# A change to a kernel

A Trainium2 kernel in raw Bass. Each change is traced through the code before it is run; then its result is given, and at the end why.

## The inputs

From the reference program:

~~~python
kernel_name = 'mk_conv_attn_hybrid_d4_conv_nchw96_3a7fa9'
~~~

The reference program's inputs, by name, type and shape:

~~~text
x: float32 [64, 96, 28, 28]
L0_conv_r_w1: float32 [24, 96]
L0_conv_r_b1: float32 [24]
L0_conv_r_w2: float32 [4, 24]
L0_conv_r_b2: float32 [4]
L0_conv_exp_w: float32 [576, 96]
L0_conv_bn1_g: float32 [576]
L0_conv_bn1_b: float32 [576]
L0_conv_bn1_m: float32 [576]
L0_conv_bn1_v: float32 [576]
L0_conv_dw_w: float32 [4, 576, 5, 5]
L0_conv_bn2_g: float32 [576]
L0_conv_bn2_b: float32 [576]
L0_conv_bn2_m: float32 [576]
L0_conv_bn2_v: float32 [576]
L0_conv_se_w1: float32 [24, 576]
L0_conv_se_b1: float32 [24]
L0_conv_se_w2: float32 [576, 24]
L0_conv_se_b2: float32 [576]
L0_conv_pw_w: float32 [4, 96, 576]
L0_conv_bn3_g: float32 [96]
L0_conv_bn3_b: float32 [96]
L0_conv_bn3_m: float32 [96]
L0_conv_bn3_v: float32 [96]
L1_conv_W_in: float32 [96, 384]
L1_conv_b_in: float32 [384]
L1_conv_w_dw: float32 [192, 1, 3, 3]
L1_conv_b_dw: float32 [192]
L1_conv_A_log: float32 [768, 16]
L1_conv_Dp: float32 [768]
L1_conv_W_x: float32 [768, 38]
L1_conv_W_delta: float32 [6, 768]
L1_conv_b_delta: float32 [768]
L1_conv_ln_g: float32 [192]
L1_conv_ln_b: float32 [192]
L1_conv_W_out: float32 [192, 96]
L2_attn_w1: float32 [192, 96]
L2_attn_bn1_gamma: float32 [192]
L2_attn_bn1_beta: float32 [192]
L2_attn_bn1_mean: float32 [192]
L2_attn_bn1_var: float32 [192]
L2_attn_r: float32 [192, 192]
L2_attn_i: float32 [192, 192]
L2_attn_rb: float32 [192]
L2_attn_ib: float32 [192]
L2_attn_w2: float32 [96, 192]
L2_attn_bn2_gamma: float32 [96]
L2_attn_bn2_beta: float32 [96]
L2_attn_bn2_mean: float32 [96]
L2_attn_bn2_var: float32 [96]
L2_ffn_W1: float32 [384, 96]
L2_ffn_b1: float32 [384]
L2_ffn_W2: float32 [96, 384]
L2_ffn_b2: float32 [96]
L3_attn_Wqkv: float32 [96, 288]
L3_attn_bqkv: float32 [288]
L3_attn_Wff: float32 [96, 96]
L3_attn_bff: float32 [96]
L3_ffn_W1: float32 [384, 96]
L3_ffn_b1: float32 [384]
L3_ffn_W2: float32 [96, 384]
L3_ffn_b2: float32 [96]
~~~

## The kernel

This version passes the check below. Parts that the changes do not touch are left out, as marked.

~~~python
import concourse.bass as bass
from concourse import mybir
from contextlib import ExitStack
F32 = mybir.dt.float32
F16 = mybir.dt.float16
F8 = mybir.dt.float8e5
ALU = mybir.AluOpType
ACT = mybir.ActivationFunctionType
C = 96
HW = 28
L = HW * HW
HALF = L // 2
E = 4
HID = 6 * C
T0 = 6
G = 4
GC = C // G
KT = 5
KP = KT * GC
TAPS = T0 * KT * G
M0 = HID // 64
RHID = 24
D2 = 192
NS = 16
S3 = D2 // 64
IMAGES = M0 + S3
DR = 6
NK = 6
DECAYS = 2
PRODS = 2
STATES = 4
BSLOTS = 4
SLOTS = 2
PAIRS = [(s, m, r) for s in range(S3) for m in range(NS // 2) for r in range(2)]
NP = len(PAIRS)
NU = 2 * NP
TURNS = NP // 2
GROUP = NP // S3
HH = 192
FT = 99
FQ = 4
FN = FQ * FT
HFF = 384
PW = 32
PIX = PW * PW
HROWS = 14 * PW
SETUP_LINKS = 51
LEAD_LINKS = 4
TAIL_LINKS = 2
DVE_LINKS = LEAD_LINKS + TAIL_LINKS
TK = 112
NT = L // TK
class Signal:
    def __init__(self, sem, per, first=0):
        self.sem, self.per, self.first = sem, per, first
    def at(self, i, count=None):
        return i * self.per + self.first + (self.per if count is None else count)
def later(i):
    return not (isinstance(i, int) and i == 0)
END = 1000
LOG_EXP = "natural_log_exp_and_others"
MIXER_AT, FFN_AT, ATTN_AT = 12, (58, 84), 70
def slot(k):
    return 2 * k - 0.9
NEAR = 2
SECOND = 1.2
CONVS = (("expand", 0), ("expand", 1), ("expand", 2), ("expand", 3), ("conv", 0, 0), ("conv", 0, 1), ("conv", 1, 0), ("expand", 4), ("conv", 1, 1),
         ("conv", 2, 0), ("expand", 5), ("conv", 2, 1), ("expand", 6), ("conv", 3, 0), ("expand", 7), ("conv", 3, 1), ("expand", 8),
         ("conv", 4, 0), ("conv", 4, 1), ("conv", 5, 0), ("conv", 5, 1))
CONV_SLOTS = (1, 2, 3, 4, 6, 7, 9, 10, 11, 13, 14, 15, 16, 17, 18, 19, 20, 21, 23, 24, 26)
HEAD = {name: slot(k) for name, k in zip(CONVS, CONV_SLOTS)}
HEAD.update({("hidden",): 53.1, ("gate",): 55.1, ("point", 0): 58.1, ("point", 1): 60.3, ("group",): 63.1,
             ("proj", 0): 67.1, ("proj", 1): 69.1, ("proj", 2): 71.1, ("conv3", 0): 73.1, ("conv3", 1): 75.1, ("conv3", 2): 77.1,
             ("dbl",): 81.1, ("delta", 0, 0): 84.3, ("delta", 0, 1): 85.1, ("delta", 1, 0): 87.1, ("delta", 1, 1): 89.1,
             ("mix", 0): 91.1, ("mix", 1): 93.1})
FAR = {("delta", m, h): slot(k) + SECOND * h for m, k in ((2, 8), (3, 12), (4, 22), (5, 25)) for h in range(2)}
AT = {**HEAD, **FAR}
READ_AT = {name: at + (2.4 if name[0] in ("conv", "conv3", "mix") else 1.8) for name, at in HEAD.items()}
READ_AT.update({("hidden",): 54.5, ("gate",): 56.5, ("dbl",): 83.9, ("delta", 0, 0): 86.0, ("delta", 0, 1): 87.0, ("delta", 1, 0): 89.0, ("delta", 1, 1): 91.0})
READ_AT.update({("delta", m, h): AT["delta", m, 0] + (1.4, 1.8)[h] for m in range(NEAR, NK) for h in range(2)})
LOG_AT = {0: (87.6, 88.6, 91.0), 1: (91.6, 92.6, 94.0)}
LOG_AT.update({m: (AT["delta", m, 0] + 3.4, AT["delta", m, 0] + 5.4, AT["delta", m, 0] + 6.9) for m in range(NEAR, NK)})
KERNEL_AT = ((3, 5), (7, 9), (17, 19), (25, 27), (33, 35), (41, 43))
def in_order(places):
    return {name: n for n, name in enumerate(sorted(places, key=places.get))}
FIRST, LOOP, LAST = 0, 1, 2
ORDER = [in_order({("first mix", 0): -2.0, ("first mix", 1): -1.0, **HEAD}), in_order(AT), in_order(FAR)]
def rounds_before(span):
    stage, p = span
    return 0 if stage == FIRST else len(ORDER[FIRST]) + p * len(ORDER[LOOP])
def bank(span, *name):
    return rounds_before(span) + ORDER[span[0]][name] + 1
def go_on(steps, at):
    while steps and min(s.at for s in steps) <= at:
        min(steps, key=lambda s: s.at).next()
class Beside:
    def __init__(self, steps):
        self.steps, self.at = steps, -END
        self.next()
    def next(self):
        self.at = next(self.steps, END + 1)
class Chain:
    def __init__(self, eng, sem, per):
        self.eng, self.sem, self.per, self.at, self.base = eng, sem, per, 0, 0
    def link(self, ins, alone=None):
        self.at += 1
        ins.then_inc(self.sem, 1)
        value = self.base + self.at
        self.eng.wait_ge(self.sem, value)
        if alone is not None:
            alone()
def build(nc, NB, A):
    ctx = ExitStack()
    with ctx:
        def sb(name, shape, dt=F32):
            return ctx.enter_context(nc.sbuf_tensor(name, shape, dt))
        def ps(name, cols):
            return ctx.enter_context(nc.psum_tensor(name, [128, cols], F32))
        def sig(name, per=1, first=0):
            return Signal(ctx.enter_context(nc.semaphore(name)), per, first)
        Y = ps("scan_sum", 512)
        S = ps("state_sum", 1024)
        DP = ps("decay_even", 1024)
        TT = ps("pair", 1024)
        P = ps("bank", 512)
        T = [TT[:, 0:512], TT[:, 512:1024]]
# ... lines 127 to 232 left out
        bc_dram = nc.dram_tensor("bc_rows", [NB, 1 + 2 * NS, L], F32).ap()
        x1_dram = nc.dram_tensor("x1_kept", [NB, C, L], F32).ap()
        hid_dram = nc.dram_tensor("expanded_images", [HID, PIX], F32).ap()
        xx_dram = nc.dram_tensor("conv_in_images", [D2, PIX], F32).ap()
# ... lines 237 to 253 left out
        even_r, odd_r = sig("even_decay", NP), sig("odd_decay", NP)
        drive_r, state_r, folded, prod_r, summed = (sig("drive_ready", NU), sig("state_ready", NU), sig("states_folded", NP),
                                                    sig("prod_ready", NP), sig("summed", NP))
        y_r, xs_r = sig("y_ready", S3), sig("xn_again")
# ... lines 258 to 276 left out
        def param(dst, src):
            loads.append((dst, src))
        def bc(ap, p):
            return ap.partition_broadcast(p)
# ... lines 281 to 305 left out
        PARAMS = 16 * len(loads)
        xg = A["x"].rearrange("b c l -> c b l")
        PG = min(4, NB)
# ... lines 309 to 314 left out
        def decay_of(j):
            return decay[:, j // 2 % DECAYS, :] if j % 2 else DP[:, 0:L]
        def u_of(m):
            return xc[m // 2][:, :] if m % 2 == 0 else xc[m // 2][:, ::-1]
        def rows_in(t, h):
            return rep_in[t % 2][h], 16 * KT * (t // 2 + 1)
        def rows3_in(s):
            return rep3_in[s % 2], 96 * (s // 2 + 1)
        def image_out(c):
            return image_st[c % 2], 32 * (c // 2 + 1)
        def sample_of(t, i):
            return t[i, :, :] if isinstance(i, int) else t[bass.ds(i, 1), :, :].rearrange("b c l -> (b c) l")
        @block.sync
        def _(sp):
            def alone():
                sp.sem_inc(sp_go.sem, 1)
# ... lines 331 to 344 left out
            def load_x(i):
                src = sample_of(A["x"], i)
                if later(i):
                    sp.wait_ge(x1_st.sem, x1_st.at(i, 0))
                sp.dma_start(xin[:, :], src).then_inc(x_in.sem, 16)
            def load_x1(i):
                src = sample_of(x1_dram, i)
                if later(i):
                    sp.wait_ge(x2_r.sem, x2_r.at(i, 0))
                else:
                    sp.wait_ge(x1_st.sem, x1_st.at(0))
                sp.dma_start(x1[:, :], src).then_inc(x1_in.sem, 16)
            def row(i, n, p):
                t = bc_dram[i, 1 + n, :] if isinstance(i, int) else bc_dram[bass.ds(i, 1), 1 + n, :].rearrange("b l -> (b l)")
                return t.partition_broadcast(p)
            def load_b(b, src):
                sp.dma_start(Bb[:, b % BSLOTS, :], src).then_inc(b_ld[b % BSLOTS].sem, 16)
            def pair_rows(i, q):
                return [row(i, NS + 2 * (q % (NS // 2)) + e, 64) for e in range(2)]
            def load_c(q, pair):
                for e, src in enumerate(pair):
                    sp.dma_start(Cb[64 * e:64 * e + 64, q % SLOTS, :], src).then_inc(c_ld[q % SLOTS].sem, 16)
            def inputs(i, ahead):
                yield 0.0
                if ahead:
                    load_x(i + 1)
                yield 20.0
                load_x1(i)
            def b_rows(i, ahead):
                for b in range(BSLOTS, 2 * TURNS + (BSLOTS if ahead else 0)):
                    q, e = divmod(b - BSLOTS, 2)
                    yield 4 * q + 1.9 + 0.8 * e
                    src = row(i if b < 2 * TURNS else i + 1, b % NS, 128)
                    if b == 2 * TURNS:
                        sp.wait_ge(bc_st.sem, bc_st.at(i + 1))
                        alone()
                    sp.wait_ge(drive_r.sem, drive_r.at(i, 4 * q + 2 + e + 1))
                    load_b(b, src)
            def c_rows(i, ahead):
                for q in range(1, TURNS + (1 if ahead else 0)):
                    yield 4 * q - 2.4 if q > 1 else 2.0
                    pair = pair_rows(i if q < TURNS else i + 1, q)
                    if q > 1:
                        sp.wait_ge(prod_r.sem, prod_r.at(i, 2 * q - 2))
                    elif later(i):
                        sp.wait_ge(prod_r.sem, prod_r.at(i, 0))
                    load_c(q, pair)
            def images(i, span):
                for c in range(IMAGES):
                    name = ("expand", c) if c < M0 else ("proj", c - M0)
                    t, row0 = (hid_dram, 64 * c) if c < M0 else (xx_dram, 64 * (c - M0))
                    yield READ_AT[name] + 0.5
                    sp.wait_ge(bank_read.sem, bank(span, *name))
                    for h in range(2):
                        sp.dma_start(t[row0:row0 + 64, 2 * PW + HROWS * h:2 * PW + HROWS * h + HROWS],
                                     image[64 * h:64 * h + 64, c % 2, :]).then_inc(image_st[c % 2].sem, 16)
            def shifted(i, span, h):
                for t in range(T0):
# ... lines 403 to 407 left out
                    for c in range(first, last + 1):
                        stored, count = image_out(c)
                        sp.wait_ge(stored.sem, stored.at(i, count))
                        alone()
                    if t == 0 and not later(i):
                        sp.wait_ge(s_border.sem, 16 * 2 * IMAGES)
                    loaded, _ = rows_in(t, h)
# ... lines 415 to 417 left out
            def shifted3(i, span):
                for s in range(S3):
                    yield max(READ_AT["proj", s] + 2.0, AT["conv3", s - 2] + 1.6 if s >= 2 else 0.0)
                    sp.wait_ge(bank_filled.sem, bank(span, "conv", T0 - 1, s) if s < 2 else bank(span, "conv3", s - 2))
                    alone()
                    stored, count = image_out(M0 + s)
                    sp.wait_ge(stored.sem, stored.at(i, count))
                    loaded, _ = rows3_in(s)
                    for h in range(2):
                        for dy in range(3):
                            src = xx_dram[64 * s:64 * s + 64, PW * (14 * h + 1 + dy):PW * (14 * h + 1 + dy) + HROWS].rearrange("(g c) l -> c g l", g=2)
                            sp.dma_start(rep[32 * dy:32 * dy + 32, s % 2, 2 * h:2 * h + 2, :], src).then_inc(loaded.sem, 16)
            def experts(span):
                yield AT["point", 1] + 3.0
                sp.wait_ge(bank_filled.sem, bank(span, "point", 1))
                sp.dma_start(pww, A["pww"]).then_inc(stack_in.sem, 16)
                yield AT["proj", 2] + 2.0
                sp.wait_ge(bank_filled.sem, bank(span, "proj", 2))
                sp.dma_start(dww, A["dww"]).then_inc(stack_in.sem, 16)
            def lead(i, span):
                return [Beside(images(i, span)), Beside(shifted(i, span, 0)), Beside(shifted(i, span, 1)), Beside(shifted3(i, span)),
                        Beside(experts(span))]
            def period(i, ahead):
                loaders = [Beside(inputs(i, ahead)), Beside(b_rows(i, ahead)), Beside(c_rows(i, ahead))]
                go_on(loaders + (lead(i + 1, (LOOP, i)) if ahead else []), END)
            def store(i):
                sp.wait_ge(o_r.sem, o_r.at(i))
                sp.dma_start(sample_of(A["out"], i), t2[:, :]).then_inc(out_st.sem, 16)
            sp.wait_ge(s_prep.sem, 2)
            load_x(0)
            go_on(lead(0, (FIRST, 0)), END)
            sp.wait_ge(bc_st.sem, bc_st.at(0))
            for b in range(BSLOTS):
# ... lines 451 to 461 left out
        def _(pe):
            def alone():
                pe.sem_inc(pe_go.sem, 1)
            def mm(out, lhsT, rhs, start=True, stop=True):
                return pe.matmul(out, lhsT, rhs, start=start, stop=stop)
# ... lines 467 to 473 left out
            def half(t, h):
                return t[:, h * HALF:(h + 1) * HALF]
            def expand(i, span, c):
                yield AT["expand", c]
                pe.wait_ge(bank_read.sem, bank(span, "expand", c) - 1)
                if c == 0:
                    pe.wait_ge(x_in.sem, x_in.at(i))
                for h in range(2):
                    last = mm(P[64 * h:64 * h + 64, 0:HALF], expT[:, 64 * c:64 * c + 64], half(xin, h))
                last.then_inc(bank_filled.sem, 1)
            def conv(i, span, t, h):
                for dx, wait in enumerate((0.0, 0.3, 0.6, 1.2, 1.5)):
                    yield AT["conv", t, h] + wait
                    if dx == 0:
                        pe.wait_ge(bank_read.sem, bank(span, "conv", t, h) - 1)
                        loaded, count = rows_in(t, h)
                        pe.wait_ge(loaded.sem, loaded.at(i, count))
                        pe.wait_ge(taps_r.sem, taps_r.at(i, 2 * t + 2))
                    for g in range(G):
                        src = rep[0:KP, h, g, :].rearrange("p (y x) -> p y x", x=PW)[:, :, dx:dx + HW]
                        last = mm(P[32 * g:32 * g + 32, 0:HALF], taps[:, t % 2, G * dx + g, :], src, start=dx == 0, stop=dx == KT - 1)
                last.then_inc(bank_filled.sem, 1)
# ... lines 496 to 535 left out
            def pre(i, span):
# ... lines 537 to 565 left out
                last.then_inc(bank_filled.sem, 1)
                yield from steps(i, span, 0, NEAR)
            def steps(i, span, first, end):
                for m in range(first, end):
                    for h in range(2):
                        yield AT["delta", m, h]
                        pe.wait_ge(bank_read.sem, bank(span, "delta", m, h) - 1)
                        mm(P[:, 0:HALF], wdl[64 * h:64 * h + DR, m, :], dbl[64 * h:64 * h + DR, :]).then_inc(bank_filled.sem, 1)
            def scan(i, *between):
                for p in range(NP):
                    pe.wait_ge(state_r.sem, state_r.at(i, 2 * p + 2))
                    if p >= 1 or later(i):
                        pe.wait_ge(prod_r.sem, prod_r.at(i, p))
                    for h in range(2):
                        for e in range(2):
                            j = 2 * p + e
                            last = mm(S[64 * e:64 * e + 64, 512 * h:512 * h + HALF], fold[:, :], half(state[:, j % STATES, :], h))
                    last.then_inc(folded.sem, 1)
                    go_on(between, 2 * p + 2)
                    if p >= 1:
                        summation(i, p - 1)
                    elif later(i):
                        summation(i - 1, NP - 1)
                    go_on(between, 2 * p + 3)
                go_on(between, END)
            def summation(i, p):
                s, m, r = PAIRS[p]
                if p % GROUP == 0:
                    if s >= 1 or later(i):
                        pe.wait_ge(y_r.sem, y_r.at(i, s))
                    pe.wait_ge(xc_in.sem, xc_in.at(i))
# ... lines 597 to 603 left out
            def over_channels(out, t):
                for b in range(S3):
                    last = mm(out[:, 0:HALF], mean192[:, :], t[b], start=b == 0, stop=b == S3 - 1)
                return last
            def gate(i, b):
                for h in range(2):
                    last = mm(T[1][64 * h:64 * h + 64, 0:HALF], winz[:, b, :], xs[:, h * HALF:(h + 1) * HALF])
                last.then_inc(z_mm1.sem, 1)
# ... lines 612 to 642 left out
            def norm(i, at, n, read, counts):
                yield at
                for h in range(2):
                    pe.wait_ge(read.sem, read.at(i, counts[h]))
                    mm(T[h][0:C, 0:HALF], less96[:, :], t2[:, h * HALF:(h + 1) * HALF]).then_inc(lm.sem, 1)
                yield at + 2
                for h in range(2):
                    pe.wait_ge(lq.sem, lq.at(i, 2 * n + h + 1))
                    mm(T[h][0:C, 0:HALF], mean96[:, :], w[1][0:C, h * HALF:(h + 1) * HALF]).then_inc(lv.sem, 1)
# ... lines 652 to 737 left out
                    yield ATTN_AT + 13
                    pe.wait_ge(sm_r.sem, sm_r.at(i, 5))
                    mm(T[h][0:C, 0:HALF], zz[:, :], xa[:, h * HALF:(h + 1) * HALF], stop=False)
                    mm(T[h][0:C, 0:HALF], ident[0:C, 0:C], t2[:, h * HALF:(h + 1) * HALF], start=False).then_inc(a_mm.sem, 1)
            def tail(i):
                yield from post(i)
                yield from mixer(i)
                yield from ffn(i, 0, FFN_AT[0])
                yield from attention(i)
                yield from ffn(i, 1, FFN_AT[1])
            def lead(i, span):
                yield from head(i, span)
                yield from pre(i, span)
            def ahead(i, span):
                return Beside(lead(i, span)), Beside(mix(i + 1, span))
            go_on([Beside(mix(0, (FIRST, 0), True))], END)
            go_on(list(ahead(0, (FIRST, 0))), END)
            scan(0, Beside(steps(0, (LOOP, 0), NEAR, NK)), *ahead(1, (LOOP, 0)))
            with pe.Fori(1, NB - 1) as i:
                scan(i, Beside(tail(i - 1)), Beside(steps(i, (LOOP, i), NEAR, NK)), *ahead(i + 1, (LOOP, i)))
            scan(NB - 1, Beside(tail(NB - 2)), Beside(steps(NB - 1, (LAST, NB - 1), NEAR, NK)))
            summation(NB - 1, NP - 1)
            go_on([Beside(tail(NB - 1))], END)
        def two(t, rows=128):
            return t.rearrange("p (h c) -> p h c", h=2)
        def banks(t, rows=128):
            return t[0:rows, :].rearrange("p (h c) -> p h c", h=2)[:, :, 0:HALF]
        @block.scalar
        def _(act):
            chain = Chain(act, act_s.sem, 1)
            table = [None]
            def exponentials():
                if table[0] != LOG_EXP:
                    act.preload_act_table_set(LOG_EXP)
                table[0] = LOG_EXP
            def ac(out, in_, f, bias=0.0, scale=1.0, **more):
                if f in (ACT.Silu, ACT.Sigmoid, ACT.Sqrt):
                    table[0] = f
                return act.activation(out, in_, f, bias=bias, scale=scale, **more)
            act.wait_ge(s_par.sem, PARAMS)
            act.wait_ge(s_const.sem, 1)
            ac(bn1[:, 3, :], bn1[:, 3, :], ACT.Sqrt, bias=eps[:, 0:1])
            ac(bn2[:, 3, :], bn2[:, 3, :], ACT.Sqrt, bias=eps[:, 0:1])
            ac(bn3[:, 3, :], bn3[:, 3, :], ACT.Sqrt, bias=eps[0:C, 0:1])
            ac(bn5[:, 3, :], bn5[:, 3, :], ACT.Sqrt, bias=eps[0:C, 1:2])
            ac(bnr[:, 3, :], bnr[:, 3, :], ACT.Sqrt, bias=eps[0:C + 1, 1:2])
            ac(alog[:, :, :], alog[:, :, :], ACT.Exp).then_inc(s_prea.sem, 1)
            act.wait_ge(s_prep.sem, 1)
            ac(hdn, P[0:RHID, 0:NB], ACT.Relu, bias=rb1[:, :], scale=1.0 / L).then_inc(s_prea.sem, 1)
            act.wait_ge(s_setup.sem, 2)
            ac(le, lg, ACT.Exp).then_inc(s_prea.sem, 1)
            act.wait_ge(s_setup.sem, 3)
            act.wait_ge(s_cpool.sem, 1)
            def inside(c):
                return image[:, c % 2, :].rearrange("p (y x) -> p y x", x=PW)[:, :, 2:2 + HW]
            def rows_of(t):
                return t[:, 0:HALF].rearrange("p (y x) -> p y x", x=HW)
            def stored(i, c):
                last, count = image_out(c)
                if c >= 2 or later(i):
                    act.wait_ge(last.sem, last.at(i, count - 32))
            def expanded(i, span, c):
                yield READ_AT["expand", c]
                act.wait_ge(bank_filled.sem, bank(span, "expand", c))
                stored(i, c)
                ac(inside(c), rows_of(P), ACT.Silu, bias=bn1[:, 1, c:c + 1], scale=bn1[:, 0, c:c + 1]).then_inc(bank_read.sem, 1)
            def convolved(i, span, t, h):
                yield READ_AT["conv", t, h]
                m = 2 * t + h
                act.wait_ge(bank_filled.sem, bank(span, "conv", t, h))
                ac(dwo[:, m, :], P[:, 0:HALF], ACT.Silu, bias=bn2[:, 1, t:t + 1], scale=bn2[:, 0, t:t + 1],
                   accum_out=ssum[:, m:m + 1]).then_inc(bank_read.sem, 1)
            def shares(i):
                yield AT["mix", 0] - 4
                act.wait_ge(rwc_r.sem, rwc_r.at(i))
                for e in range(E):
                    ac(share[:, e, :], ident[:, :], ACT.Copy, scale=rwc[:, e:e + 1]).then_inc(share_r.sem, 1)
            def mixed(span, first=False):
                names = [("first mix" if first else "mix", n) for n in range(2)]
                yield READ_AT["mix", 0]
                act.wait_ge(bank_filled.sem, bank(span, *names[0]))
                ac(kern[:, :], P[0:KP, 0:TAPS], ACT.Copy)
                ac(pwm[:, 0:288], P[:, TAPS:TAPS + 288], ACT.Copy).then_inc(bank_read.sem, 1)
                yield READ_AT["mix", 1]
                act.wait_ge(bank_filled.sem, bank(span, *names[1]))
                ac(pwm[:, 288:576], P[:, 0:288], ACT.Copy).then_inc(bank_read.sem, 1)
            def head(i, span):
                for name in CONVS:
                    yield from expanded(i, span, name[1]) if name[0] == "expand" else convolved(i, span, *name[1:])
                yield READ_AT["hidden",]
                act.wait_ge(bank_filled.sem, bank(span, "hidden"))
                ac(zse[32:32 + RHID, :], P[32:32 + RHID, 0:1], ACT.Silu, bias=seb1[32:32 + RHID, :], scale=1.0 / L).then_inc(bank_read.sem, 1)
                yield READ_AT["gate",]
                act.wait_ge(bank_filled.sem, bank(span, "gate"))
                ac(sc[:, :], P[:, 0:T0], ACT.Sigmoid).then_inc(bank_read.sem, 1)
                ac(xin[:, :], xin[:, :], ACT.Identity, bias=bn3[:, 1, :]).then_inc(xb_r.sem, 1)
            def pre(i, span):
                yield 66.5
                exponentials()
                act.wait_ge(g_var.sem, g_var.at(i))
                ac(gst[:, 6:7], gst[:, 6:7], ACT.Ln, bias=eps[0:C, 1:2]).then_inc(g_log.sem, 1)
                act.wait_ge(g_log.sem, g_log.at(i))
                ac(gst[:, 6:7], gst[:, 6:7], ACT.Exp, scale=-0.5).then_inc(g_rs.sem, 1)
                act.wait_ge(g_rs.sem, g_rs.at(i))
                ac(gst[:, 7:8], gst[:, 7:8], ACT.Copy, scale=gst[:, 6:7]).then_inc(g_sh.sem, 1)
                act.wait_ge(g_sh.sem, g_sh.at(i))
                ac(xn1, xin[:, :], ACT.Identity, bias=gst[:, 7:8], scale=gst[:, 6:7]).then_inc(xn1_r.sem, 1)
                act.wait_ge(xn1_r.sem, xn1_r.at(i))
                act.dma_start(sample_of(x1_dram, i), xin[:, :]).then_inc(x1_st.sem, 16)
                for s in range(S3):
                    yield READ_AT["proj", s]
                    act.wait_ge(bank_filled.sem, bank(span, "proj", s))
                    stored(i, M0 + s)
                    ac(inside(M0 + s), rows_of(P), ACT.Identity, bias=b_in[:, s:s + 1]).then_inc(bank_read.sem, 1)
                for s in range(S3):
                    yield READ_AT["conv3", s]
                    act.wait_ge(bank_filled.sem, bank(span, "conv3", s))
                    if later(i):
                        act.wait_ge(summed.sem, summed.at(i - 1, GROUP * s + 1))
                    for h in range(2):
                        rows, cols = slice(64 * h, 64 * h + 64), slice(HALF * h, HALF * h + HALF)
                        last = ac(xc[s][rows, cols], P[rows, 0:HALF], ACT.Silu, bias=b3[rows, s:s + 1])
                    last.then_inc(bank_read.sem, 1)
                    act.wait_ge(bank_read.sem, bank(span, "conv3", s))
                    for h in range(2):
                        rows, other, cols = slice(64 * h, 64 * h + 64), slice(64 - 64 * h, 128 - 64 * h), slice(HALF * h, HALF * h + HALF)
                        act.dma_start(xc[s][other, cols], xc[s][rows, cols]).then_inc(xc_in.sem, 16)
                yield READ_AT["dbl",]
                act.wait_ge(bank_filled.sem, bank(span, "dbl"))
                ac(dbl, P[0:64 + DR + 2 * NS, 0:HALF], ACT.Copy).then_inc(bank_read.sem, 1)
                act.wait_ge(bank_read.sem, bank(span, "dbl"))
                for h in range(2):
                    act.dma_start(sample_of(bc_dram[:, 1:, h * HALF:(h + 1) * HALF], i), dbl[64 * h + DR:64 * h + DR + 2 * NS, :]).then_inc(bc_st.sem, 16)
            def positive(i, span, first, end):
                for m in range(first, end):
                    for h in range(2):
                        yield READ_AT["delta", m, h]
                        if h == 0 and m == 0 and later(i):
                            act.wait_ge(drive_r.sem, drive_r.at(i - 1, 2 * GROUP))
                        elif h == 0 and m == NEAR and later(i):
                            act.wait_ge(drive_r.sem, drive_r.at(i, 0))
                        cols = slice(h * HALF, (h + 1) * HALF)
                        act.wait_ge(bank_filled.sem, bank(span, "delta", m, h))
                        ac(delta[:, m, cols], P[:, 0:HALF], ACT.Relu, bias=bdl[:, m:m + 1])
                        ac(du[:, m, cols], P[:, 0:HALF], ACT.Abs, bias=bdl[:, m:m + 1]).then_inc(bank_read.sem, 1)
            def log_exp(i, span, m):
                yield LOG_AT[m][0]
                exponentials()
                act.wait_ge(bank_read.sem, bank(span, "delta", m, 1))
                ac(du[:, m, :], du[:, m, :], ACT.Exp, scale=-1.0).then_inc(dl_e.sem, 1)
            def log_of(i, m):
                yield LOG_AT[m][1]
                exponentials()
                act.wait_ge(dl_e.sem, dl_e.at(i, m + 1))
                ac(du[:, m, :], du[:, m, :], ACT.Ln, bias=eps[:, 3:4]).then_inc(dl_l.sem, 1)
            def logs(i, span):
                yield from log_exp(i, span, 0)
                yield from log_exp(i, span, 1)
                yield from log_of(i, 0)
                yield from log_of(i, 1)
            def far_logs(i, span):
                for m in range(NEAR, NK):
                    yield from log_exp(i, span, m)
                    yield from log_of(i, m)
            def decaying(i, j):
                s, m, r = PAIRS[j // 2]
                k, n = 2 * s + r, 2 * m + j % 2
                exponentials()
                if m == 0:
                    act.wait_ge(dl_r.sem, dl_r.at(i, k + 1))
                back, signal = (2 * DECAYS, odd_r) if j % 2 else (2, even_r)
                if j >= back or later(i):
                    act.wait_ge(state_r.sem, state_r.at(i, j - back + 1))
                ac(decay_of(j), delta[:, k, :], ACT.Exp, scale=alog[:, k, n:n + 1]).then_inc(signal.sem, 1)
            def scan(i, ahead, *between):
                for j in range(2, NU + 2 if ahead else NU, 2):
                    for n in (j + 1, j):
                        if n < NU:
                            decaying(i, n)
                        else:
                            decaying(i + 1, n - NU)
                        go_on(between, j - 2 if n > j else j - 1)
                go_on(between, END)
            def kept(i):
                for s in range(2):
                    yield 2 * GROUP * (s + 1) + 3.5
                    if later(i):
                        act.wait_ge(yc_r.sem, yc_r.at(i - 1))
                    act.wait_ge(summed.sem, summed.at(i, GROUP * (s + 1)))
                    ac(yk[:, s, :], Y[:, 0:HALF], ACT.Copy).then_inc(y_r.sem, 1)
            def post(i):
                yield 0.4
                act.wait_ge(x1_in.sem, x1_in.at(i))
                act.wait_ge(gk_r.sem, gk_r.at(i, 2))
                ac(xs, x1[:, :], ACT.Identity, bias=gk[:, 1:2], scale=gk[:, 0:1]).then_inc(xs_r.sem, 1)
                yield 2.5
                act.wait_ge(summed.sem, summed.at(i))
                ac(y[:, 2, :], Y[:, 0:HALF], ACT.Copy).then_inc(y_r.sem, 1)
                yield from gating(i, 0)
                yield 5.5
                act.wait_ge(yc_r.sem, yc_r.at(i))
                ac(sq, y, ACT.Square).then_inc(sq1_r.sem, 1)
                yield from gating(i, 1)
                yield 6.5
                exponentials()
                act.wait_ge(v1_mm.sem, v1_mm.at(i))
                ac(r192, T[0][:, 0:HALF], ACT.Ln, bias=eps[:, 1:2]).then_inc(ln1_l.sem, 1)
                act.wait_ge(ln1_l.sem, ln1_l.at(i))
                ac(r192, r192, ACT.Exp, scale=-0.5).then_inc(r1_r.sem, 1)
                yield from gating(i, 2)
                yield 11.5
                act.wait_ge(o1_mm.sem, o1_mm.at(i))
                act.wait_ge(out_st.sem, out_st.at(i, 0))
                ac(two(t2[:, :]), banks(TT, C), ACT.Copy).then_inc(x2_r.sem, 1)
            def gating(i, b):
                yield 3.6 + 2 * b
                act.wait_ge(z_mm1.sem, z_mm1.at(i, b + 1))
                ac(sz[:, b, :], T[1][:, 0:HALF], ACT.Silu, bias=b_z[:, b:b + 1]).then_inc(sz_r.sem, 1)
            def norm(i, at, n):
                yield at + 0.5
                cols = [slice(h * HALF, (h + 1) * HALF) for h in range(2)]
                for h in range(2):
                    act.wait_ge(lm.sem, lm.at(i, 2 * n + h + 1))
                    ac(w[0][0:C, cols[h]], T[h][0:C, 0:HALF], ACT.Copy)
                    ac(w[1][0:C, cols[h]], T[h][0:C, 0:HALF], ACT.Square).then_inc(lq.sem, 1)
                yield at + 2.5
                exponentials()
                for h in range(2):
                    act.wait_ge(lv.sem, lv.at(i, 2 * n + h + 1))
                    ac(w[1][0:C, cols[h]], T[h][0:C, 0:HALF], ACT.Ln, bias=eps[0:C, 1:2]).then_inc(ll.sem, 1)
                for h in range(2):
                    act.wait_ge(ll.sem, ll.at(i, 2 * n + h + 1))
                    ac(w[1][0:C, cols[h]], w[1][0:C, cols[h]], ACT.Exp, scale=-0.5).then_inc(lr.sem, 1)
            def mixer(i):
                yield from norm(i, MIXER_AT, 0)
                yield 16.5
                act.wait_ge(ln_r.sem, ln_r.at(i, 1))
                ac(w[2][0:C + 1, 0:1], xa[:, 0:1], ACT.Copy)
                ac(w[2][0:C + 1, 1:FN], xa[:, L - 1:L - FN:-1], ACT.Copy).then_inc(rev_r.sem, 1)
                for p in range(2):
                    yield 18.5 + 2 * p
                    for b in range(2):
                        act.wait_ge(hf_mm.sem, hf_mm.at(i, 2 * p + b + 1))
                        ac(w[3 + b][0:FT, 2 * HH * p:2 * HH * (p + 1)], T[b][0:FT, 0:2 * HH], ACT.Relu).then_inc(hf_r.sem, 1)
                yield 41.5
                act.wait_ge(s_r.sem, s_r.at(i))
                ac(w[4][0:FT, 0:FQ * HH], w[4][0:FT, 0:FQ * HH], ACT.Relu).then_inc(rl_r.sem, 1)
                ac(w[5][0:FT, 0:FQ * HH], w[5][0:FT, 0:FQ * HH], ACT.Relu).then_inc(rl_r.sem, 1)
                yield 43.5
                act.wait_ge(pe_r.sem, pe_r.at(i))
                ac(w[5][0:C, :], t2[:, :], ACT.Identity, bias=bn5[:, 1, :]).then_inc(t2b_r.sem, 1)
                for m in range(2):
# ... lines 990 to 1024 left out
            def tail(i):
                yield from post(i)
                yield from mixer(i)
                yield from ffn(i, 0, FFN_AT[0])
                yield from attention(i)
                yield from ffn(i, 1, FFN_AT[1])
            def lead(i, span):
                yield from head(i, span)
                yield from pre(i, span)
                yield from positive(i, span, 0, NEAR)
            def stacks(i, span):
                yield from shares(i)
                yield from mixed(span)
            def ahead(i, span):
                return Beside(lead(i, span)), Beside(logs(i, span))
            def far(i, span):
                return Beside(kept(i)), Beside(positive(i, span, NEAR, NK)), Beside(far_logs(i, span))
            go_on([Beside(shares(0))], END)
            go_on([Beside(mixed((FIRST, 0), True))], END)
            go_on([*ahead(0, (FIRST, 0)), Beside(stacks(1, (FIRST, 0)))], END)
            decaying(0, 0)
            decaying(0, 1)
            scan(0, True, *far(0, (LOOP, 0)), *ahead(1, (LOOP, 0)), Beside(stacks(2, (LOOP, 0))))
            with act.Fori(1, NB - 1) as i:
                table[0] = None
                scan(i, True, Beside(tail(i - 1)), *far(i, (LOOP, i)), *ahead(i + 1, (LOOP, i)), Beside(stacks(i + 2, (LOOP, i))))
            table[0] = None
            scan(NB - 1, False, Beside(tail(NB - 2)), *far(NB - 1, (LAST, NB - 1)))
            go_on([Beside(tail(NB - 1))], END)
        @block.vector
        def _(v):
            chain = Chain(v, dve_s.sem, DVE_LINKS)
            def alone():
                v.sem_inc(dve_go.sem, 1)
            link = chain.link
            def tt(out, a, b, op):
                return v.tensor_tensor(out, a, b, op)
            def wide(t, q):
                return t[:, :].unsqueeze(1).to_broadcast([FT, q, HH])
# ... lines 1064 to 1095 left out
            def fold_norm(t, rows):
                link(v.reciprocal(t[0:rows, 3, :], t[0:rows, 3, :]))
                link(tt(t[0:rows, 0, :], t[0:rows, 0, :], t[0:rows, 3, :], ALU.mult))
                link(tt(t[0:rows, 2, :], t[0:rows, 2, :], t[0:rows, 0, :], ALU.mult))
                link(tt(t[0:rows, 1, :], t[0:rows, 1, :], t[0:rows, 2, :], ALU.subtract))
# ... lines 1101 to 1120 left out
            def shares(i):
                yield AT["mix", 0] - 6
                v.tensor_copy(rwc[:, :], rw[:, i, :] if isinstance(i, int) else
                              rw[:, bass.ds(i, 1), :].rearrange("p b e -> p (b e)")).then_inc(rwc_r.sem, 1)
# ... lines 1125 to 1141 left out
                v.scalar_tensor_tensor(gst[:, 1:2], gst[:, 4:5], gst[:, 4:5], gst[:, 5:6], ALU.mult, ALU.add).then_inc(g_in.sem, 1)
            def pre(i, span):
                yield 65
                if later(i):
                    v.wait_ge(g_sh.sem, g_sh.at(i, 0))
                v.tensor_copy(gk[:, :], gst[:, 6:8]).then_inc(gk_r.sem, 1)
                v.wait_ge(bank_filled.sem, bank(span, "group"))
                v.tensor_copy(gst[:, 2:4], P[0:C, 0:2]).then_inc(bank_read.sem, 1)
                v.wait_ge(bank_read.sem, bank(span, "group"))
                link(tt(gst[:, 6:7], gst[:, 2:3], gst[:, 2:3], ALU.mult))
                v.tensor_scalar(gst[:, 7:8], gst[:, 2:3], -1.0, None, ALU.mult)
                tt(gst[:, 6:7], gst[:, 3:4], gst[:, 6:7], ALU.subtract).then_inc(g_var.sem, 1)
            def steps(i, first, end):
                for m in range(first, end):
                    yield LOG_AT[m][2]
                    v.wait_ge(dl_l.sem, dl_l.at(i, m + 1))
                    tt(delta[:, m, :], delta[:, m, :], du[:, m, :], ALU.add).then_inc(dl_r.sem, 1)
                    v.wait_ge(xc_in.sem, xc_in.at(i))
                    v.wait_ge(dl_r.sem, dl_r.at(i, m + 1))
                    tt(du[:, m, :], delta[:, m, :], u_of(m), ALU.mult).then_inc(du_r.sem, 1)
            def scan(i, ahead, *between):
                def product(i, p):
                    q = p // 2
                    v.wait_ge(c_ld[q % SLOTS].sem, c_ld[q % SLOTS].at(i, 32 * (q // SLOTS + 1)))
                    v.wait_ge(folded.sem, folded.at(i, p + 1))
                    if p >= PRODS or later(i):
                        v.wait_ge(summed.sem, summed.at(i, p - PRODS + 1))
                    tt(two(prod[:, p % PRODS, :]), banks(S), two(Cb[:, q % SLOTS, :]), ALU.mult).then_inc(prod_r.sem, 1)
                def driving(i, j):
                    s, m, r = PAIRS[j // 2]
                    b = 2 * (j // 4) + j % 2
                    v.wait_ge(b_ld[b % BSLOTS].sem, b_ld[b % BSLOTS].at(i, 16 * (b // BSLOTS + 1)))
                    if m == 0:
                        v.wait_ge(du_r.sem, du_r.at(i, 2 * s + r + 1))
                    if j >= 2 or later(i):
                        v.wait_ge(state_r.sem, state_r.at(i, j - 1))
                    tt(drive[:, j % 2, :], du[:, 2 * s + r, :], Bb[:, b % BSLOTS, :], ALU.mult).then_inc(drive_r.sem, 1)
                def scanning(j):
                    if j % 2 == 0:
                        v.wait_ge(even_r.sem, even_r.at(i, j // 2 + 1))
                    else:
                        v.wait_ge(odd_r.sem, odd_r.at(i, j // 2 + 1))
                    v.wait_ge(drive_r.sem, drive_r.at(i, j + 1))
                    v.tensor_tensor_scan(state[:, j % STATES, :], decay_of(j), drive[:, j % 2, :], 0.0,
                                         ALU.mult, ALU.add).then_inc(state_r.sem, 1)
                if i is None:
                    product(NB - 1, NP - 1)
                    return
                if not later(i):
                    driving(i, 0)
                for p in range(NP):
                    scanning(2 * p)
                    go_on(between, 2 * p)
                    scanning(2 * p + 1)
                    if p < NP - 1:
                        driving(i, 2 * p + 2)
                    elif ahead:
                        driving(i + 1, 0)
                    if p >= 1:
                        product(i, p - 1)
                    elif later(i):
                        product(i - 1, NP - 1)
                    go_on(between, 2 * p + 1)
                go_on(between, END)
            def post(i):
                yield 4
                v.wait_ge(m1_mm.sem, m1_mm.at(i))
                tt(y[:, 2, :], y[:, 2, :], T[0][:, 0:HALF], ALU.subtract)
                tt(y[:, 0:2, :], yk[:, :, :], T[0][:, 0:HALF].unsqueeze(1).to_broadcast([128, 2, HALF]), ALU.subtract).then_inc(yc_r.sem, 1)
                yield 8
                v.wait_ge(r1_r.sem, r1_r.at(i))
                v.wait_ge(yc_r.sem, yc_r.at(i))
                for b in range(S3):
                    v.scalar_tensor_tensor(y[:, b, :], y[:, b, :], ln_g[:, b:b + 1], r192, ALU.mult, ALU.mult).then_inc(yg_r.sem, 1)
                yield 9
                for b in range(S3):
                    v.wait_ge(sz_r.sem, sz_r.at(i, b + 1))
                    v.wait_ge(yg_r.sem, yg_r.at(i, b + 1))
                    v.scalar_tensor_tensor(y[:, b, :], y[:, b, :], ln_b[:, b:b + 1], sz[:, b, :], ALU.add, ALU.mult).then_inc(yn_r.sem, 1)
            def norm(i, at, n, out, **more):
                yield at + 3
                v.wait_ge(lr.sem, lr.at(i, 2 * n + 2))
                alone()
                v.tensor_tensor(out, w[0][0:C, :], w[1][0:C, :], ALU.mult, **more).then_inc(ln_r.sem, 1)
            def mixer(i):
                yield MIXER_AT
                v.wait_ge(x2_r.sem, x2_r.at(i))
                yield from norm(i, MIXER_AT, 0, xa[0:C, :])
                yield 22
                v.wait_ge(hf_r.sem, hf_r.at(i))
                tt(he, f4(3), f4(4), ALU.add).then_inc(fold_r.sem, 1)
                tt(ho, f4(3), f4(4), ALU.subtract).then_inc(fold_r.sem, 1)
                for p in range(2):
                    cols = slice(2 * p, 2 * p + 2)
# ... lines 1236 to 1304 left out
            def f4(n):
                return w[n][0:FT, 0:FQ * HH].rearrange("p (q c) -> p q c", q=FQ)
            def fl(n):
                return w[n][0:FT, 0:FQ * HH]
            def tail(i):
                yield from post(i)
                yield from mixer(i)
                yield FFN_AT[0]
                v.wait_ge(t3_r.sem, t3_r.at(i))
                yield from ffn(i, 0, FFN_AT[0])
                yield from attention(i)
                yield FFN_AT[1]
                v.wait_ge(a_r.sem, a_r.at(i))
                yield from ffn(i, 1, FFN_AT[1])
            def lead(i, span):
                yield from head(i, span)
                yield from pre(i, span)
                yield from steps(i, 0, NEAR)
            assert chain.at == SETUP_LINKS, chain.at
            go_on([Beside(shares(0))], END)
            go_on([Beside(lead(0, (FIRST, 0))), Beside(shares(1))], END)
            scan(0, True, Beside(steps(0, NEAR, NK)), Beside(lead(1, (LOOP, 0))), Beside(shares(2)))
            done = SETUP_LINKS + 2 * LEAD_LINKS
            assert chain.at == done, chain.at
            with v.Fori(1, NB - 1) as i:
                chain.base, chain.at = done - DVE_LINKS + i * DVE_LINKS, 0
                scan(i, True, Beside(tail(i - 1)), Beside(steps(i, NEAR, NK)), Beside(lead(i + 1, (LOOP, i))), Beside(shares(i + 2)))
                assert chain.at == DVE_LINKS, chain.at
            chain.base, chain.at = done + (NB - 2) * DVE_LINKS, 0
            scan(NB - 1, False, Beside(tail(NB - 2)), Beside(steps(NB - 1, NEAR, NK)))
            scan(None, False)
            v.wait_ge(xs_r.sem, xs_r.at(NB - 2))
            v.tensor_copy(gk[:, :], gst[:, 6:8]).then_inc(gk_r.sem, 1)
            go_on([Beside(tail(NB - 1))], END)
        @block.gpsimd
        def _(pool):
            def alone():
                pool.sem_inc(pool_go.sem, 1)
            pool.memset(image[:, :, :], 0.0).then_inc(s_cpool.sem, 1)
            pool.wait_ge(s_par.sem, PARAMS)
            def lead(i, span):
                for t in range(T0):
                    for part in range(2):
                        yield KERNEL_AT[t][part]
                        if part == 0:
                            if t >= 2:
                                pool.wait_ge(bank_filled.sem, bank(span, "conv", t - 2, 1))
                            elif t == 0:
                                pool.wait_ge(bank_read.sem, rounds_before(span) if span[0] != FIRST else 2)
                            alone()
                        n = KT * G // 2
                        cols = slice(n * part, n * part + n)
                        values = kern[:, t * KT * G + n * part:t * KT * G + n * part + n]
                        pool.tensor_tensor(taps[:, t % 2, cols, :], values.unsqueeze(2).to_broadcast([KP, n, 32]),
                                           cmask[:, :].unsqueeze(1).to_broadcast([KP, n, 32]), ALU.mult).then_inc(taps_r.sem, 1)
            def driving(i, j):
                s, m, r = PAIRS[j // 2]
                b = 2 * (j // 4) + j % 2
                pool.wait_ge(b_ld[b % BSLOTS].sem, b_ld[b % BSLOTS].at(i, 16 * (b // BSLOTS + 1)))
                if m == 0:
                    pool.wait_ge(du_r.sem, du_r.at(i, 2 * s + r + 1))
                pool.wait_ge(drive_r.sem, drive_r.at(i, j))
                pool.tensor_tensor(drive[:, j % 2, :], du[:, 2 * s + r, :], Bb[:, b % BSLOTS, :], ALU.mult).then_inc(drive_r.sem, 1)
            def scan(i, *between):
                for j in range(1, NU, 2):
                    driving(i, j)
                    go_on(between, j)
                go_on(between, END)
            go_on([Beside(lead(0, (FIRST, 0)))], END)
            scan(0, Beside(lead(1, (LOOP, 0))))
            with pool.Fori(1, NB - 1) as i:
                scan(i, Beside(lead(i + 1, (LOOP, i))))
            scan(NB - 1)
def lay_out(p, NB):
    import numpy as np
    f = {k: np.asarray(v) for k, v in p.items()}
    a = {}
    a["x"] = f["x"].reshape(NB, C, L)
    chunk = np.array([[64 * m + p % 64 for m in range(M0)] for p in range(128)])
    held = (np.arange(128) % 32 < GC)[:, None] & np.ones((1, T0), bool)
    tile = np.where(held, np.array([[C * t + GC * (p // 32) + p % 32 for t in range(T0)] for p in range(128)]), 0)
    bn = lambda n: np.stack([f[n + "_" + s] for s in ("g", "b", "m", "v")])
    a["expT"] = f["L0_conv_exp_w"].T
    dw = f["L0_conv_dw_w"].reshape(E, T0, G, GC, KT, KT)
    a["dww"] = dw.transpose(4, 3, 0, 1, 5, 2).reshape(KP, E, TAPS)
    a["cmask"] = np.arange(KP)[:, None] % GC == np.arange(32)[None]
    a["pww"] = np.where(held, f["L0_conv_pw_w"][:, :, tile], 0).transpose(2, 0, 3, 1).reshape(128, E, T0 * C)
    a["seT1"] = np.where(held, f["L0_conv_se_w1"][:, tile], 0).transpose(1, 2, 0)
    a["seT2"] = np.where(held[:, :, None], f["L0_conv_se_w2"][tile], 0).transpose(2, 1, 0)
    a["seb1"], a["seb2"] = f["L0_conv_se_b1"][:, None], np.where(held, f["L0_conv_se_b2"][tile], 0)
    a["bn1"] = bn("L0_conv_bn1")[:, chunk].transpose(1, 0, 2)
    a["bn2"] = np.where(held, bn("L0_conv_bn2")[:, tile], np.array([1, 0, 0, 1])[:, None, None]).transpose(1, 0, 2)
    a["bn3"] = bn("L0_conv_bn3").T[:, :, None]
    a["rT1"], a["rT2"] = f["L0_conv_r_w1"].T, f["L0_conv_r_w2"].T
    a["rb1"], a["rb2"] = f["L0_conv_r_b1"][:, None], f["L0_conv_r_b2"]
    a["bn3"] = bn("L0_conv_bn3").T[:, :, None]
    third = np.array([[64 * s + p % 64 for s in range(S3)] for p in range(128)])
    a["win"], a["b_in"] = f["L1_conv_W_in"][:, :D2].reshape(C, S3, 64), f["L1_conv_b_in"][third]
# ... lines 1403 to 1440 left out
def kernel(**inputs):
    import numpy as np
    import concourse.bacc as bacc
    from concourse.bass_utils import run_bass_kernel_spmd
    n_samples = np.asarray(inputs["x"]).shape[0]
    nc = bacc.Bacc("TRN2", target_bir_lowering=False, num_devices=1)
    arrays = {f"in_{name}": a for name, a in lay_out(inputs, n_samples).items()}
    args = {name[3:]: nc.dram_tensor(name, a.shape, F32, kind="ExternalInput").ap() for name, a in arrays.items()}
    args["out"] = nc.dram_tensor("out_dram", (n_samples, C, L), F32, kind="ExternalOutput").ap()
    build(nc, n_samples, args)
    r = run_bass_kernel_spmd(nc, [arrays], core_ids=[0])
    return np.asarray(r.results[0]["out_dram"]).reshape(n_samples, C, HW, HW)
~~~

## The check

Each version is built for the chip and then run in the instruction-level simulator with its race detector on. The run must end, and the outputs must be finite and agree with the reference within bounds. A version can fail by a data race, a semaphore race, a deadlock, NaN or inf, wrong values, a read of memory that it has not written, or a refusal by the build. The simulator fills memory that was never written with NaN and refuses most reads of bytes that still belong to an earlier tile.

## Change 1, to the kernel above

~~~diff
--- before.py
+++ after.py
@@ -59,6 +59,7 @@
     return not (isinstance(i, int) and i == 0)
 END = 1000
 LOG_EXP = "natural_log_exp_and_others"
+SILU = "silu_and_others"
 MIXER_AT, FFN_AT, ATTN_AT = 12, (58, 84), 70
 def slot(k):
     return 2 * k - 0.9
@@ -770,8 +771,12 @@
                 if table[0] != LOG_EXP:
                     act.preload_act_table_set(LOG_EXP)
                 table[0] = LOG_EXP
+            def gates():
+                if table[0] != SILU:
+                    act.preload_act_table_set(SILU)
+                table[0] = SILU
             def ac(out, in_, f, bias=0.0, scale=1.0, **more):
-                if f in (ACT.Silu, ACT.Sigmoid, ACT.Sqrt):
+                if f in (ACT.Sigmoid, ACT.Sqrt):
                     table[0] = f
                 return act.activation(out, in_, f, bias=bias, scale=scale, **more)
             act.wait_ge(s_par.sem, PARAMS)
@@ -798,12 +803,14 @@
                     act.wait_ge(last.sem, last.at(i, count - 32))
             def expanded(i, span, c):
                 yield READ_AT["expand", c]
+                gates()
                 act.wait_ge(bank_filled.sem, bank(span, "expand", c))
                 stored(i, c)
                 ac(inside(c), rows_of(P), ACT.Silu, bias=bn1[:, 1, c:c + 1], scale=bn1[:, 0, c:c + 1]).then_inc(bank_read.sem, 1)
             def convolved(i, span, t, h):
                 yield READ_AT["conv", t, h]
                 m = 2 * t + h
+                gates()
                 act.wait_ge(bank_filled.sem, bank(span, "conv", t, h))
                 ac(dwo[:, m, :], P[:, 0:HALF], ACT.Silu, bias=bn2[:, 1, t:t + 1], scale=bn2[:, 0, t:t + 1],
                    accum_out=ssum[:, m:m + 1]).then_inc(bank_read.sem, 1)
@@ -825,6 +832,7 @@
                 for name in CONVS:
                     yield from expanded(i, span, name[1]) if name[0] == "expand" else convolved(i, span, *name[1:])
                 yield READ_AT["hidden",]
+                gates()
                 act.wait_ge(bank_filled.sem, bank(span, "hidden"))
                 ac(zse[32:32 + RHID, :], P[32:32 + RHID, 0:1], ACT.Silu, bias=seb1[32:32 + RHID, :], scale=1.0 / L).then_inc(bank_read.sem, 1)
                 yield READ_AT["gate",]
@@ -851,6 +859,7 @@
                     ac(inside(M0 + s), rows_of(P), ACT.Identity, bias=b_in[:, s:s + 1]).then_inc(bank_read.sem, 1)
                 for s in range(S3):
                     yield READ_AT["conv3", s]
+                    gates()
                     act.wait_ge(bank_filled.sem, bank(span, "conv3", s))
                     if later(i):
                         act.wait_ge(summed.sem, summed.at(i - 1, GROUP * s + 1))
@@ -911,12 +920,12 @@
                 ac(decay_of(j), delta[:, k, :], ACT.Exp, scale=alog[:, k, n:n + 1]).then_inc(signal.sem, 1)
             def scan(i, ahead, *between):
                 for j in range(2, NU + 2 if ahead else NU, 2):
-                    for n in (j + 1, j):
+                    for n in (j, j + 1):
                         if n < NU:
                             decaying(i, n)
                         else:
                             decaying(i + 1, n - NU)
-                        go_on(between, j - 2 if n > j else j - 1)
+                        go_on(between, j - 1.5 if n == j else j - 1)
                 go_on(between, END)
             def kept(i):
                 for s in range(2):
@@ -951,6 +960,7 @@
                 ac(two(t2[:, :]), banks(TT, C), ACT.Copy).then_inc(x2_r.sem, 1)
             def gating(i, b):
                 yield 3.6 + 2 * b
+                gates()
                 act.wait_ge(z_mm1.sem, z_mm1.at(i, b + 1))
                 ac(sz[:, b, :], T[1][:, 0:HALF], ACT.Silu, bias=b_z[:, b:b + 1]).then_inc(sz_r.sem, 1)
             def norm(i, at, n):
@@ -1192,11 +1202,11 @@
                 for p in range(NP):
                     scanning(2 * p)
                     go_on(between, 2 * p)
-                    scanning(2 * p + 1)
                     if p < NP - 1:
                         driving(i, 2 * p + 2)
                     elif ahead:
                         driving(i + 1, 0)
+                    scanning(2 * p + 1)
                     if p >= 1:
                         product(i, p - 1)
                     elif later(i):
@@ -1364,6 +1374,8 @@
                 if m == 0:
                     pool.wait_ge(du_r.sem, du_r.at(i, 2 * s + r + 1))
                 pool.wait_ge(drive_r.sem, drive_r.at(i, j))
+                if j >= 2 or later(i):
+                    pool.wait_ge(state_r.sem, state_r.at(i, j - 1))
                 pool.tensor_tensor(drive[:, j % 2, :], du[:, 2 * s + r, :], Bb[:, b % BSLOTS, :], ALU.mult).then_inc(drive_r.sem, 1)
             def scan(i, *between):
                 for j in range(1, NU, 2):
~~~

### Trace

1. Hunks in order.
 - A constant `SILU = "silu_and_others"` is added.
 - `gates()` preloads that set and writes `table[0]`; `ac` no longer records Silu.
 - `gates()` is called in `expanded`, `convolved`, `head` ("hidden"), the `conv3` part of `pre`, and `gating`.
 - ACT `scan`: decays go even then odd (`for n in (j, j + 1)`), and `between` runs to j - 1.5 after the even one. This touches `DP`, `decay`, `even_r`, `odd_r`.
 - DVE `scan`: `driving(i, 2p+2)` (or `driving(i + 1, 0)`) moves ahead of `scanning(2p+1)`. This touches `drive`, `drive_r`, `state_r`.
 - Pool `driving`: one more wait, `state_r.at(i, j - 1)`.

2. Constants: S3=3, 8 values of m, 2 of r, so NP=48, NU=96, GROUP=16. `drive_r` and `state_r` have per=96, first=0, so `at(i, c)` = 96i + c. `drive` slots are j % 2, `state` slots j % 4. Odd decays use `decay[:, j // 2 % 2]`; even ones use `DP`.

3. Table sets. Does dropping Silu from `ac` leave a wrong table active? `gates()` stands before every printed Silu activation. At "gate", Sigmoid still sets `table[0]`, so a later `exponentials()` or `gates()` reloads. A Silu in left-out ffn or attention lines would leave `table[0]` stale. The Trainium skill's ScalarE page says a back-end pass puts a load before every activation that needs one, so stale tracking costs time rather than values. Whether the set name exists is not settled by that page, which lists only some names; a small residue remains. The loop still begins with `table[0] = None`.

4. ACT order: can it deadlock or overwrite a decay? Even j waits `state_r` ≥ 96i + j - 1, i.e. `scanning(j-2)` done, the last reader of `DP`. Odd j+1 has back 4 and waits 96i + (j+1) - 3 = 96i + j - 2, i.e. `scanning(j-3)` done, the last reader of that `decay` slot.
 First trip, j=2: even waits 1, odd 3 waits 0. Middle, j=48: even waits 47, odd 49 waits 46. Last, j=96: `decaying(i+1, 0)` waits 96(i+1) - 1, which is `scanning(94)`; odd waits 96(i+1) - 2.
 `scanning(j-2)` uses the even decay issued one pair earlier, so issue order makes no cycle. Slots stay protected.

5. ACT side work at j - 1.5. Example: `kept` at 35.5 waits for 16 sums. It is now issued at j=38 after decay 38 and before decay 39. The sixteenth sum needs `product(15)`, which the DVE issues after `scanning(33)`, whose decay was issued long before. PE reaches `summation(15)` in trip p=16 after state 34. Nothing there needs decay 39. Some summation lines are left out, but this dependence needs none of them.

6. DVE `driving(i, 2p+2)` placed early: is slot 0 free? It waits `state_r` ≥ 96i + 2p+1, so `scanning(2p)` has finished reading `drive[:, 0]`. For p=0 that is 1; for p=24 it is 49; for p=47 the next sample's drive 0 waits 96(i+1) - 1 = 96i + 95, again `scanning(94)`. The slot is safe.
 At the last trip it also needs `du_r.at(i+1, 1)`: the step at 91.0 is issued by `go_on(between, 94)` at the latest, before this drive. Its b row is loaded on `drive_r` ≥ 96i + 91, which does not need `scanning(95)`. No deadlock shows.

7. Pool `driving`, odd j=2p+1: is slot 1 free? The new wait is `state_r` ≥ 96i + 2p, i.e. `scanning(2p-1)` done. For j=1, i=0 it is skipped and nobody has read the slot. For j=49 it is 48. For j=1, i=1 it is 96, the previous sample's `scanning(95)`. The write-after-read hazard created by moving the DVE drive is closed by this line.

8. What about the reverse direction, the read of slot 1 after Pool wrote it? `scanning(2p+1)` waits `drive_r.at(i, 2p+2)`. The count is fed by two engines: DVE increments for even drives and Pool for odd ones. In the old order `driving(2p+2)` stood behind `scanning(2p+1)`, whose wait for 2p+2 forced Pool's drive 2p+1 to be counted first. The increments alternated strictly. The diff removes exactly that predecessor.

9. First trip, i=0. DVE drive 0 brings `drive_r` to 1. Pool's drive 1 then waits for 1 and begins writing `drive[:, 1]`. `scanning(0)` also waits for 1, runs, and `state_r` becomes 1. Now DVE issues `driving(0, 2)`: its waits are `b_ld`, `du_r` if m is 0, and `state_r` ≥ 1. None concerns Pool's drive 1. Its increment and Pool's both aim at `drive_r`, unordered. `scanning(1)` waits for 2, and either one gives it.
 If DVE's comes first, the scan reads `drive[:, 1]` while Pool is still writing it. The Trainium skill's GPSIMD page puts a two-input elementwise op on GpSimd at about twice the Vector time, so one Pool multiply spans roughly a scan plus a multiply on the DVE. Neither order is secured by time either.

10. Does another path order them? `b_ld` for drive 2: b = 2*(2//4) + 0 = 0, loaded in the preamble. `du_r` comes from DVE steps. `even_r` comes from ACT, whose `decaying` waits only on `state_r` and `dl_r`. `state_r` = 1 comes from `scanning(0)`, which needs `drive_r` ≥ 1 only. No chain includes Pool's drive 1.
 Middle, p=24: `driving(50)` needs state 49, b = 24, whose load waits q=10, e=0, count 43; Pool's drive 49 is unrelated. Last, p=47: `driving(i+1, 0)` increments while Pool's drive 95 may be pending, and `scanning(95)` waits 96i + 96. The same hole exists on every trip but p=47 of the last sample, where `ahead` is false.

11. Other waits on the count: Pool for j=2p+3 waits 2p+3. DVE drive 2p+4 needs state 2p+3 first, and its own drive 2p+1 precedes in Pool's stream, so that value needs all three. The ambiguous wait is the odd scan's. SP's b-row waits also use totals: for e=1, 4q + 4 may be reached with DVE drive 4q+4 instead of Pool drive 4q+3, the same flaw, there releasing a `Bb` slot Pool may still read.

12. Weighing. Table names carry a little build risk; decay order, slot reuse and deadlock close. The certain fault is the `drive_r` wait for 2p+2 that the unordered increments of DVE drive 2p+2 and Pool drive 2p+1 can both meet, already at `scanning(1)` of sample 0. The unordered read of `drive[:, 1]` is its consequence and the runner-up label. The forecast is a semaphore race on `drive_r`.

Verdict before the run: it fails with a semaphore race (chance of passing: 4 in 100).

### Result

The version failed with a semaphore race.

~~~text
SemaphoreRace: DVE (I-7916) waits for semaphore $150 drive_ready >= 2, which can be met by Pool (I-10857) (incremented it to 2) and also by DVE (I-7913) (incremented it to 3): on hardware the wait may pass after either.
~~~

## Trying a fix

Steps 8 and 9 found it: `scanning(1)` is I-7916, waiting for 2; Pool's I-10857 is drive 1, DVE's I-7913 the advanced drive 2. DVE `driving` must wait for Pool's count. Separately, `LOG_AT[0]` needs 92.0: the new ACT order closes a cycle before `scanning(92)`.

~~~diff
--- before.py
+++ after.py
@@ -80,5 +80,5 @@
 READ_AT.update({("hidden",): 54.5, ("gate",): 56.5, ("dbl",): 83.9, ("delta", 0, 0): 86.0, ("delta", 0, 1): 87.0, ("delta", 1, 0): 89.0, ("delta", 1, 1): 91.0})
 READ_AT.update({("delta", m, h): AT["delta", m, 0] + (1.4, 1.8)[h] for m in range(NEAR, NK) for h in range(2)})
-LOG_AT = {0: (87.6, 88.6, 91.0), 1: (91.6, 92.6, 94.0)}
+LOG_AT = {0: (87.6, 88.6, 92.0), 1: (91.6, 92.6, 94.0)}
 LOG_AT.update({m: (AT["delta", m, 0] + 3.4, AT["delta", m, 0] + 5.4, AT["delta", m, 0] + 6.9) for m in range(NEAR, NK)})
 KERNEL_AT = ((3, 5), (7, 9), (17, 19), (25, 27), (33, 35), (41, 43))
@@ -1186,4 +1186,5 @@
                     if j >= 2 or later(i):
                         v.wait_ge(state_r.sem, state_r.at(i, j - 1))
+                        v.wait_ge(drive_r.sem, drive_r.at(i, j))
                     tt(drive[:, j % 2, :], du[:, 2 * s + r, :], Bb[:, b % BSLOTS, :], ALU.mult).then_inc(drive_r.sem, 1)
                 def scanning(j):
~~~

Drives count alternately again, which also mends SP's row waits; the added wait asks only what the following odd scan asks. At 91.0 the DVE waited for `dl_l`, issued by ACT after decay 94, which needs `scanning(92)`; at 92.0 that scan is already issued, and the step still precedes `driving(i + 1, 0)`. The main risk is a similar cycle through left-out tail lines, since ACT's side work moved; it looks small. Chance of passing: 85 in 100.

The patched version passed the check.

The pass shows that no wait on `drive_r` is reported as ambiguous any longer and that the run ends. It does not prove the `LOG_AT` hunk, since the patched version had both hunks; the patched version was not run on a chip. The patch cures the fault, and the order of the change stays. It makes DVE drive 2p+2 wait for Pool's drive 2p+1, which two separate counts would not.

## Why change 1 failed

A waited count must be reachable by only one set of increments, or the others must be ordered after the wait or after those it counts. Here the DVE's increment for drive 2 is ordered neither after the wait of `scanning(1)` nor after Pool's increment for drive 1. Before the change, the odd scan's wait, standing ahead of the DVE drive, kept Pool's increment first. The Trainium skill's architecture page says engines synchronize only through semaphores, so on a chip `scanning(1)` could read `drive[:, 1]` before Pool has finished it (not run).

By the code there is a second fault, which no run showed: an engine must not block on a signal that its partner issues only after waiting for that engine's own later work. In `logs`, `log_of(i, 0)` follows `log_exp(i, span, 1)` at 91.6. The old order issued it after decay 95, which needs only `scanning(91)`.

The trace in hindsight. The forecast was right. Steps 8 to 10 decided it.

Step 6's "No deadlock shows" is false by the printed code. The step at 91.0 runs in `go_on(between, 91)`, before `scanning(92)`, and waits for `dl_l`. With the new order ACT issues that signal at 92.5, after decay 94, whose wait for 96i + 93 needs `scanning(92)`. Step 12's "deadlock close" falls with it. The patched version moves the DVE step to 92.0, behind that scan.

Step 4's "issue order makes no cycle" is false for the same reason: it left out the side work issued between the decays. Its "odd 3 waits 0" is a harmless slip: at i=0, j=3 is below `back` = 4, so the wait is skipped.

Step 11's SP wait for 4q + 4 is a real fault by the code, though no message shows it. The patched version mends it, because DVE drive 4q+4 now waits for 4q + 4.

Step 3's doubt on the set name is settled for the build: the patched version keeps it. Steps 3 and 5 touched left-out lines. Step 9's time comparison was an estimate.

To carry over. When two engines increment one semaphore in turn and a change moves one engine's increment ahead of a wait in its own stream, check whether that wait was what kept the other engine's increment first, and whether each waited value can still be reached by only one set of increments, any other increment being ordered after the wait or after those it counts. When issue order moves as well, recheck where side work now falls: a signal issued behind a new wait may be one that the awaited engine is blocked on.
